# Attentional factorization machine scoring over sparse embeddings with a linear term

A Trainium2 kernel in raw Bass, and a series of changes to it. Each change is traced through the code, then its result is given.

The batch is cut into `QUADS` quads of four 128-row tiles, and each engine runs its own program over quads and fields, ordered by explicit semaphores. Most embedding rows are gathered by DMA; the four fields in `LOOK` are fetched on TensorE by multiplying one-hot chunk selectors in `onehot` with `look_parts`, a table that ScalarE and VectorE split into a high and a low part. VectorE forms the pair products in `ring`, 16 pairs to a group. TensorE applies the attention and final weights into `first`, `sums_s` and `sums_f`, and ScalarE does the ReLU, most copies out of PSUM and the exponentials of a softmax with its maximum subtracted. Up to eight groups make a bank, which is transposed in `back` (the last bank's finals in `first[1]`) and moved home to `score` and `final`; the last bank of each quad but the last is finished during the next quad.

## The inputs

The reference program's inputs, by name, type and shape:

~~~text
r_dense: float32 [2048, 13]
r_sparse: int32 [2048, 26]
L0_rec_embed_tables: float32 [26, 12500, 32]
L0_rec_att_w_w: float32 [32, 8]
L0_rec_att_w_b: float32 [8]
L0_rec_att_d_w: float32 [8, 1]
L0_rec_att_d_b: float32 [1]
L0_rec_fin_w: float32 [45, 1]
L0_rec_fin_b: float32 [1]
~~~

## The kernel

This version passes the check below. Parts that the changes do not touch are left out, as marked.

~~~python
from contextlib import ExitStack
import concourse.bass as bass
from concourse import mybir
P = 128
G = 4
COL_TILES = 4
PAIRS_C = 4
PAIRS_G = COL_TILES * PAIRS_C
TILE = P // COL_TILES
GROUPS_B = 8
ROWS_G = P // GROUPS_B
PAIRS_B = GROUPS_B * PAIRS_G
RING = 4
HIDDEN = 6
BATCH = 4
ROWS_SP = 32
SP_FIELD = 24
TILES_SP = (1, 2, 2, 1)
PLACED = 2
SP_PLACE = 21
SP_FIRST = 13
LOOK = (3, 9, 15, 19)
CHUNKS = 7
CHUNK_ROWS = 14
PART_ROWS = CHUNKS * CHUNK_ROWS
CHUNK_DT = mybir.dt.float16
PARTS = 2
HALVES = (slice(0, 4), slice(4, 7))
TILE_FIELDS = (1, 2, 4, 5, 6, 8, 9, 10, 11, 13, 14, 16, 18, 20, 22)
TILE_FIELDS_LAST = tuple(range(1, 13))
ONEHOTS = 3
CHUNK_BLOCKS = 4
CHUNK_FIELDS = {0: 1, 1: 6, 2: 11, 3: 17}
SPLIT_FIELD = {2: 4, 3: 8}
DMA_SCRATCH = 8192
DIRECT_LAST = 21
FINALS_HOME_FIELD, LATE_EXP_FIELD, LATE_SUMS_FIELD = 2, 3, 5
FIRST_FIELDS = 13
def layout(n_fields, n_dense):
    at, cols = 0, {}
    for name, width in (("offset", n_fields), ("w", TILE), ("fin", GROUPS_B * TILE), ("d", 2 * TILE), ("bias_a", 1),
                        ("bias_s", 1), ("dense_w", n_dense), ("fin_b", 1), ("ident", P),
                        ("look_chunk", CHUNKS), ("look_row", CHUNK_ROWS)):
        cols[name] = slice(at, at + width)
        at += width
    return cols, at
def attention_fm(nc, dense, sparse, tables, params, look_index, sp_index, chunk_numbers, out):
    f32, i32, f32r = mybir.dt.float32, mybir.dt.int32, mybir.dt.float32r
    ALU, ACT, AX = mybir.AluOpType, mybir.ActivationFunctionType, mybir.AxisListType
    B, F = sparse.shape
    assert P * CHUNKS <= 2 ** 11
    V, D = tables.shape[1:]
    N_DENSE = dense.shape[1]
    T = B // P
    QUADS = T // G
    PAIRS = F * (F - 1) // 2
    GROUPS = -(-PAIRS // PAIRS_G)
    BANKS = -(-GROUPS // GROUPS_B)
    FULL = BANKS - 1
    LAST = PAIRS - (GROUPS - 1) * PAIRS_G
    LAST_C = -(-LAST // COL_TILES)
    EARLY_PAIRS = FULL * PAIRS_B
    END_GROUPS = GROUPS - FULL * GROUPS_B
    WIDTH = (GROUPS - 1) * PAIRS_G + LAST_C * COL_TILES
    COPIES = F - 1
    LOOKS = len(LOOK)
    assert P * PART_ROWS >= V and P * PART_ROWS - V <= V and LOOK[-1] < F - 1 and CHUNK_ROWS * D <= PAIRS_C * P
    TILES_Q = LOOKS * G
    TILES = QUADS * TILES_Q
    assert len(TILE_FIELDS) + 1 == TILES_Q and len(TILE_FIELDS_LAST) == TILES_Q - G and CHUNK_BLOCKS == LOOKS
    def place_of(tile):
        return tile // TILES_Q, tile % TILES_Q // G, tile % G
    def tiles_beside(q, f):
        if f == 0:
            return list(range(G)) if q == 0 else []
        at = G + q * TILES_Q
        fields = TILE_FIELDS + (F,) if q < QUADS - 1 else TILE_FIELDS_LAST
        return [at + k for k, beside in enumerate(fields) if beside == f and at + k < TILES]
    for q in range(QUADS):
        for f in range(1, F):
            for tile in tiles_beside(q, f):
                of, n, g = place_of(tile)
                assert f + 1 < LOOK[n] if of == q else of == q + 1 and LOOK[n] < f
    SHARED_LAST = next(f for f in range(F) if f * (f + 1) // 2 >= (GROUPS_B + 1) * PAIRS_G) - 3
    look_bank, shared_through = [], []
    for q in range(QUADS):
        for f in range(F + 1):
            for tile in tiles_beside(q, f):
                look_bank.append(1 if f <= SHARED_LAST and look_bank and look_bank[-1] == 0 else 0)
        shared_through.append(max(tile for tile in range(len(look_bank)) if look_bank[tile]) + 1)
    def taken_before(tile):
        return max([t + 1 for t in range(tile) if look_bank[t] == look_bank[tile]], default=0)
    def gathers_of(f):
        if f in LOOK:
            return 0
        return G - PLACED if f == SP_FIELD else G
    PLACED_COLS = slice((G - PLACED) * D, G * D)
# ... lines 98 to 107 left out
    PIECES = len(pieces)
    def pieces_before_field(f):
        return sum(1 for piece in pieces if piece[0] < f)
    def pieces_through_group(g):
        return sum(1 for piece in pieces if piece[1] < (g + 1) * PAIRS_G)
    def groups_of(f):
        first, end = f * (f - 1) // 2 // PAIRS_G, f * (f + 1) // 2 // PAIRS_G
        return list(range(first, GROUPS if f == F - 1 else end)) if f else []
# ... lines 116 to 119 left out
    BATCHES = len(batch_ends)
    def batches_through_group(gr):
        return 1 + sum(1 for end in batch_ends if end < gr)
    def place(gr):
        return gr % BATCH * 2 + gr % GROUPS_B // BATCH
    EARLY_FIELD = 1 + next(f for f in range(F) if FULL * GROUPS_B in groups_of(f))
    assert EARLY_FIELD < F - 1
    def pairs_c(gr):
        return PAIRS_C if gr < GROUPS - 1 else LAST_C
    def turned_by_dve(q, f):
        return f == F - 1 or q == QUADS - 1 and f >= DIRECT_LAST
# ... lines 131 to 133 left out
    with ctx:
        def sb(name, shape, dt=f32):
            return ctx.enter_context(nc.sbuf_tensor(name, shape, dt))
        def psum(name, shape):
            return ctx.enter_context(nc.psum_tensor(name, shape, f32))
        def sem(name):
            return ctx.enter_context(nc.semaphore(name))
# ... lines 141 to 148 left out
        sp_rows = sb("sp_rows", [T, P], i32)
        look_parts = sb("look_parts", [P, LOOKS, CHUNKS, PARTS, CHUNK_ROWS * D], f32r)
        index = sb("index", [QUADS * LOOKS * G, P], i32)
        index_chunk = sb("index_chunk", [QUADS * LOOKS * G, P], CHUNK_DT)
        spread = sb("spread", [QUADS * LOOKS * G, G], CHUNK_DT)
        chunk_of = sb("chunk_of", [P, CHUNK_BLOCKS, G * P], CHUNK_DT)
        look_id = sb("look_id", [P, LOOKS, T])
        look_part = sb("look_part", [P, LOOKS, T])
        look_chunk = sb("look_chunk", [P, LOOKS, T])
        look_i = sb("look_i", [P, LOOKS, T])
        look_mask = sb("look_mask", [P, LOOKS, T, CHUNK_ROWS])
        onehot = sb("onehot", [P, ONEHOTS, CHUNKS, P], f32r)
        look_masked = sb("look_masked", [P, D, CHUNK_ROWS])
        emb_t = sb("emb_t", [P, COPIES, P])
        ring = sb("ring", [P, RING, PAIRS_C, COL_TILES, P])
        hidden = sb("hidden", [P, HIDDEN, PAIRS_C * P])
        shared = sb("shared", [P, 2 * PAIRS_C * P + 2 * G * WIDTH])
        second_s, second_f = (shared[:, i * PAIRS_C * P:(i + 1) * PAIRS_C * P] for i in range(2))
        score, final = (shared[:, 2 * PAIRS_C * P + i * G * WIDTH:2 * PAIRS_C * P + (i + 1) * G * WIDTH].rearrange(
# ... lines 168 to 198 left out
        first = [psum(f"first{i}", [P, PAIRS_C * P]) for i in range(2)]
        sums_s = psum("sums_s", [P, PAIRS_C * P])
        sums_f = psum("sums_f", [P, PAIRS_C * P])
        back = psum("back", [P, PAIRS_C, P])
        back_end = first[1][:].rearrange("p (c b) -> p c b", b=P)
        assert GROUPS % 2 == 1
        looked_own = psum("looked_own", [P, PAIRS_C * P])
        looked_rows = [bank[:, 0:CHUNK_ROWS * D] for bank in (looked_own[:], back[:].rearrange("p c b -> p (c b)"))]
        chunk_first = first[0][:, 0:G * P]
        chunk_here = [turned[i][:, 2, 0:CHUNKS] for i in range(2)]
        ids_first_in = sem("ids_first_in")
        ids_in = sem("ids_in")
        offsets_in = sem("offsets_in")
        par_in = sem("par_in")
        feats_in = sem("feats_in")
        rows_steps = sem("rows_steps")
        rows_first_ready = sem("rows_first_ready")
        rows_ready = sem("rows_ready")
        sp_ids_in = sem("sp_ids_in")
        sp_steps = sem("sp_steps")
        sp_rows_ready = sem("sp_rows_ready")
        sp_gathered = [sem(f"sp_gathered{i}") for i in range(sum(TILES_SP))]
        placed_gathered = sem("placed_gathered")
        placed = sem("placed")
        gathered = [sem(f"gathered{f}") for f in range(F)]
        transposed = sem("transposed")
        turned_made = sem("turned_made")
        look_table_in = [sem(f"look_table_in{n}") for n in range(len(LOOK))]
        look_table_first_in = sem("look_table_first_in")
        look_high_made = [sem(f"look_high_made{n}") for n in range(len(LOOK))]
        look_low_made = [sem(f"look_low_made{n}") for n in range(len(LOOK))]
        spread_made = sem("spread_made")
        chunk_first_spread = sem("chunk_first_spread")
        index_in = sem("index_in")
        index_steps = sem("index_steps")
        index_chunk_made = sem("index_chunk_made")
        chunk_numbers_home = sem("chunk_numbers_home")
        chunk_of_first_in = sem("chunk_of_first_in")
        chunk_of_in = [sem(f"chunk_of_in{i}") for i in range(CHUNK_BLOCKS)]
# ... lines 238 to 276 left out
        def scores_in_bank(places):
            return back[:].rearrange("p c (e g j) -> p e g c j", g=G, j=COL_TILES)[:, places]
        def finals_in_bank(places, bank):
            return bank.rearrange("p c (j e g) -> p e g c j", e=GROUPS_B, g=G)[:, places]
        every = slice(0, GROUPS_B)
# ... lines 282 to 284 left out
        def pairs_of(tile, gr, n):
            cut = tile[:, :, gr * PAIRS_G:(gr + n) * PAIRS_G]
            return cut.rearrange("p g (e c j) -> p e g c j", c=PAIRS_C, j=COL_TILES)
        def chunk_numbers_of(block, n=1):
            rows = chunk_numbers[block:block + n].rearrange("k x -> (k x)").unsqueeze(0)
            return rows.broadcast_to((P, n * G * P))
        def ends_early_bank(q, gr):
            return q == QUADS - 1 and gr == FULL * GROUPS_B - 1
        block = ctx.enter_context(nc.Block())
        @block.sync
        def _(sp):
            by_tile = sparse.rearrange("(p t) f -> p t f", t=T)
            sp.dma_start(ids[:, 0:G], by_tile[:, 0:G]).then_inc(ids_first_in, 16)
            sp.dma_start(ids[:, G:], by_tile[:, G:]).then_inc(ids_in, 16)
            sp.dma_start(index[:], look_index).then_inc(index_in, 16)
            sp.dma_start(sp_ids[:], sp_index).then_inc(sp_ids_in, 16)
            stacked = tables.rearrange("f v d -> (f v) d")
            def load_table(n):
                rows_n = stacked[LOOK[n] * V:LOOK[n] * V + P * PART_ROWS].rearrange(
                    "(p c i) d -> p c (i d)", p=P, c=CHUNKS)
                if n == 0:
                    sp.dma_start(raw[n][:, HALVES[0]], rows_n[:, HALVES[0]]).then_inc(look_table_first_in, 16)
                    sp.dma_start(raw[n][:, HALVES[1]], rows_n[:, HALVES[1]]).then_inc(look_table_in[n], 16)
                else:
                    sp.dma_start(raw[n], rows_n).then_inc(look_table_in[n], 16)
            load_table(0)
            load_table(1)
            sp.wait_ge(sp_rows_ready, 1)
            tiles = 0
            for q in range(QUADS):
                for i in range(PLACED - TILES_SP[q], PLACED):
                    t = q * G + G - PLACED + i
                    for p in range(0, P, ROWS_SP):
                        if tiles == 0 and p == P // 4:
                            sp.wait_ge(look_low_made[0], len(HALVES))
                            load_table(2)
                        if tiles == 0 and p == P // 2:
                            sp.wait_ge(linear_steps, 3)
                            sp.wait_ge(look_low_made[1], len(HALVES))
                            load_table(3)
                        _, at = nc.values_load_multi_w_load_instructions(
                            sp_rows[t:t + 1, p:p + ROWS_SP], engines=(mybir.EngineType.SP,), min_val=0,
                            max_val=F * V - 1, skip_runtime_bounds_check_because="rows are clamped to their table")
                        for k in range(ROWS_SP):
                            sp.dma_start(emb_placed[p + k:p + k + 1, q, i * D:(i + 1) * D],
                                         stacked[bass.ds(at[k], 1), :]).then_inc(sp_gathered[tiles], 16)
                    tiles += 1
            sp.wait_ge(prob_done, 1)
            sp.dma_start(out.rearrange("(p t) -> p t", t=T), prob[:]).then_inc(stored, 16)
            sp.wait_ge(stored, 16)
        @block.gpsimd
        def _(pool):
# ... lines 337 to 362 left out
        def _(pe):
# ... lines 364 to 366 left out
            d_sel = par[:, cols["d"]].rearrange("p (e r) -> p e r", e=2)
            pe.wait_ge(par_in, 16)
            pe.wait_ge(spread_made, 1)
            pe.wait_ge(index_chunk_made, 1)
            for g in range(G):
                row = spread[:, g:g + 1].broadcast_to((QUADS * LOOKS * G, P))
                mm = nc.tensor.matmul(chunk_first[:, g * P:(g + 1) * P], row, index_chunk[:], start=True, stop=True)
            mm.then_inc(chunk_first_spread, 1)
            for q in range(QUADS):
                def look_up(tile):
                    of, n, g = place_of(tile)
                    made = (look_high_made[n], look_low_made[n])
                    pe.wait_ge(onehot_made, tile + 1)
                    if taken_before(tile):
                        pe.wait_ge(look_masked_done, taken_before(tile))
                    if look_bank[tile] and q:
                        pe.wait_ge(score_end_done, q)
                    for k in range(PARTS):
                        for c in range(CHUNKS):
                            if of == 0 and g == 0 and c in (HALVES[0].start, HALVES[1].start):
                                pe.wait_ge(made[k], 1 if c == 0 else 2)
                            mm = nc.tensor.matmul(looked_rows[look_bank[tile]], onehot[:, tile % ONEHOTS, c, :],
                                                  look_parts[:, n, c, k, :], start=c == 0 and k == 0,
                                                  stop=c == CHUNKS - 1 and k == PARTS - 1)
                    mm.then_inc(looked, 1)
                def beside(f):
                    for tile in tiles_beside(q, f):
                        look_up(tile)
                def first_products(gr):
                    pe.wait_ge(pieces_done, q * PIECES + pieces_through_group(gr))
                    if gr >= 2:
                        pe.wait_ge(relu_done, q * GROUPS + (gr - 1))
                    if gr == 1 and q:
                        pe.wait_ge(final_done, q * BANKS)
                    n = pairs_c(gr)
                    for j in range(COL_TILES):
                        mm = nc.tensor.matmul(first[gr % 2][j * TILE:(j + 1) * TILE, 0:n * P], w,
                                              ring[:, gr % RING, 0:n, j, :], start=True, stop=True)
                    mm.then_inc(first_done, 1)
                def final_products(gr):
                    n, e = gr // GROUPS_B, gr % GROUPS_B
                    if e == 0 and n:
                        pe.wait_ge(second_f_done, q * FULL + n)
                    row = fin[:, place(gr), :]
                    for j in range(COL_TILES):
                        mm = nc.tensor.matmul(sums_f[j * TILE:(j + 1) * TILE, 0:pairs_c(gr) * P], row,
                                              ring[:, gr % RING, 0:pairs_c(gr), j, :], start=e == 0,
                                              stop=e == GROUPS_B - 1 or gr >= GROUPS - 2, skip_group_check=True)
                    mm.then_inc(finals_done, 1)
                def score_products(batch):
                    first_gr, end = batch_ends[batch - 1] + 1 if batch else 0, batch_ends[batch]
                    n = first_gr // GROUPS_B
                    pe.wait_ge(relu_done, q * GROUPS + (end + 1))
                    if first_gr % GROUPS_B == 0 and n:
                        pe.wait_ge(second_s_done, q * BANKS + n)
                    for gr in range(first_gr, end + 1):
                        tile, half = place(gr) // 2, place(gr) % 2
# ... lines 424 to 428 left out
                def finals_back(n):
                    if n < FULL:
                        pe.wait_ge(second_f_done, q * FULL + (n + 1))
                        if n:
                            pe.wait_ge(score_done, q * FULL + n)
                        else:
                            pe.wait_ge(look_masked_done, shared_through[q])
                    else:
                        pe.wait_ge(second_f_end_done, q + 1)
                    home = back if n < FULL else back_end
                    for c in range(PAIRS_C):
                        mm = nc.tensor.transpose(home[:, c, :], second_f[:, c * P:(c + 1) * P], ident)
                    mm.then_inc(back_f_done, 1)
                def scores_back(n):
                    pe.wait_ge(second_s_done, q * BANKS + (n + 1))
                    if n < FULL:
                        pe.wait_ge(final_done, q * BANKS + (n + 1))
                    for c in range(PAIRS_C):
                        mm = nc.tensor.transpose(back[:, c, :], second_s[:, c * P:(c + 1) * P], ident)
                    mm.then_inc(back_s_done, 1)
# ... lines 449 to 481 left out
        def _(act):
            act.dma_start(par[:, cols["offset"]], params[:, cols["offset"]]).then_inc(offsets_in, 16)
            rest = slice(cols["offset"].stop, params.shape[1])
            act.dma_start(par[:, rest], params[:, rest]).then_inc(par_in, 16)
            act.dma_start(feats[:], dense.rearrange("(p t) n -> p t n", t=T)).then_inc(feats_in, 16)
            act.wait_ge(index_chunk_made, 1)
            act.dma_start(chunk_numbers.rearrange("k (r p) -> (k r) p", p=P), index_chunk[:]
                          ).then_inc(chunk_numbers_home, 16)
            def make_high(n, part):
                act.wait_ge(look_table_first_in if n == 0 and part == 0 else look_table_in[n], 16)
                nc.scalar.activation(look_parts[:, n, HALVES[part], 0, :], raw[n][:, HALVES[part]], ACT.Copy
                                     ).then_inc(look_high_made[n], 1)
            make_high(0, 0)
            make_high(0, 1)
            act.wait_ge(chunk_numbers_home, 16)
            act.dma_start(chunk_of[:, 1:].rearrange("p n b -> p (n b)"), chunk_numbers_of(1, LOOKS - 1)
                          ).then_inc(chunk_of_first_in, 16)
            act.wait_ge(par_in, 16)
            make_high(1, 0)
            make_high(1, 1)
            for q in range(QUADS):
                def relu_group(gr):
                    act.wait_ge(first_done, q * GROUPS + (gr + 1))
                    if gr >= HIDDEN:
                        act.wait_ge(scores_done, q * BATCHES + batches_through_group(gr - HIDDEN))
                    cut = slice(0, pairs_c(gr) * P)
                    nc.scalar.activation(hidden[:, gr % HIDDEN, cut], first[gr % 2][:, cut], ACT.Relu,
                                         bias=par[:, cols["bias_a"]]).then_inc(relu_done, 1)
                def copy_finals(n):
                    act.wait_ge(finals_done, q * GROUPS + (n + 1) * GROUPS_B)
                    if n:
                        act.wait_ge(back_f_done, q * BANKS + n)
                    nc.scalar.activation(second_f[:], sums_f[:], ACT.Copy).then_inc(second_f_done, 1)
                def copy_scores(n):
                    act.wait_ge(scores_done, q * BATCHES + batches_through_group(min((n + 1) * GROUPS_B, GROUPS) - 1))
                    if n:
                        act.wait_ge(back_s_done, q * BANKS + n)
                    nc.scalar.activation(second_s[:], sums_s[:], ACT.Identity,
                                         bias=par[:, cols["bias_s"]]).then_inc(second_s_done, 1)
                def exponentiate_late(of):
                    act.wait_ge(max_done, of + 1)
                    for g in range(G):
                        nc.scalar.activation(expd[:, g, EARLY_PAIRS:], score[:, g, EARLY_PAIRS:PAIRS], ACT.Exp,
                                             bias=neg_max[:, g:g + 1],
                                             accum_out=late[:, 0, g:g + 1]).then_inc(late_exp_done, 1)
                        if g == 1:
                            act.wait_ge(rise_done, of + 1)
                            nc.scalar.activation(fade[:], rise[:], ACT.Exp).then_inc(fade_done, 1)
                def finals_home(n, of=q):
                    act.wait_ge(back_f_done, of * BANKS + (n + 1))
                    whole = GROUPS_B if n < FULL else END_GROUPS - 1
                    mv = nc.scalar.activation(pairs_of(final, n * GROUPS_B, whole),
                                              finals_in_bank(every, back[:]) if n < FULL else finals_in_bank(end_whole, back_end), ACT.Copy)
                    if n == FULL:
                        end = final[:, :, (GROUPS - 1) * PAIRS_G:].rearrange("p g (c j) -> p g c j", j=COL_TILES)
                        mv = nc.scalar.activation(end, finals_in_bank(end_last, back_end)[:, 0, :, 0:LAST_C, :], ACT.Copy)
                    mv.then_inc(final_done, 1)
                def scores_home(n):
                    act.wait_ge(back_s_done, q * BANKS + (n + 1))
                    nc.scalar.activation(pairs_of(score, n * GROUPS_B, GROUPS_B), scores_in_bank(every),
                                         ACT.Copy).then_inc(score_done, 1)
                def exponentiate_early():
                    act.wait_ge(early_max_done, q + 1)
                    for g in range(G):
                        nc.scalar.activation(expd[:, g, 0:EARLY_PAIRS], score[:, g, 0:EARLY_PAIRS], ACT.Exp,
                                             bias=neg_max_early[:, g:g + 1],
                                             accum_out=early[:, 0, g:g + 1]).then_inc(early_exp_done, 1)
                def place_rows():
                    act.wait_ge(placed_gathered, (QUADS * PLACED - sum(TILES_SP)) * 16)
                    for i in range(sum(TILES_SP[:q]), sum(TILES_SP[:q + 1])):
                        act.wait_ge(sp_gathered[i], P * 16)
                    nc.scalar.activation(emb[:, SP_FIELD, PLACED_COLS], emb_placed[:, q, :], ACT.Copy
                                         ).then_inc(placed, 1)
                def load_chunks(n):
                    block = (q + 1) * LOOKS + n
                    if block < QUADS * LOOKS:
                        act.wait_ge(onehot_made, (block - LOOKS + 1) * G)
                        act.dma_start(chunk_of[:, n], chunk_numbers_of(block)).then_inc(chunk_of_in[n], 16)
                def copy_turned(f):
                    if (q, f) in copies:
                        act.wait_ge(transposed, q * F + (f + 1))
                        if q or f > 1:
                            act.wait_ge(pieces_done, q * PIECES + pieces_before_field(2 if f == 2 else f - 1))
                        nc.scalar.activation(turned[f % 2][:, 0, :], emb_t[:, f, :], ACT.Copy).then_inc(turned_made, 1)
                copy_turned(1)
                for f in range(1, F):
                    if f == SP_PLACE:
                        place_rows()
                    copy_turned(f + 1)
                    if q and f == FINALS_HOME_FIELD:
                        finals_home(FULL, q - 1)
                    if q and f == LATE_EXP_FIELD:
                        exponentiate_late(q - 1)
                    for n in range(LOOKS):
                        if f == CHUNK_FIELDS[n]:
                            load_chunks(n)
                    if q == 0:
                        for n in range(2, LOOKS):
                            for part in range(len(HALVES)):
                                if f == SPLIT_FIELD[n] - 1:
                                    make_high(n, part)
                    done = groups_of(f)
                    for gr in done:
                        relu_group(gr)
                        if gr == done[-1] and f == EARLY_FIELD:
                            exponentiate_early()
                        if gr % GROUPS_B == GROUPS_B - 1:
                            copy_finals(gr // GROUPS_B)
                        if gr and gr % GROUPS_B == 0 and not ends_early_bank(q, gr - 1):
                            finals_home(gr // GROUPS_B - 1)
                            copy_scores(gr // GROUPS_B - 1)
                            scores_home(gr // GROUPS_B - 1)
                        if ends_early_bank(q, gr):
                            copy_scores(FULL - 1)
                            finals_home(FULL - 1)
                            scores_home(FULL - 1)
                copy_scores(FULL)
                if q < QUADS - 1:
                    act.wait_ge(finals_done, (q + 1) * GROUPS)
                    act.wait_ge(back_f_done, q * BANKS + FULL)
                    nc.scalar.activation(second_f[:], sums_f[:], ACT.Copy).then_inc(second_f_end_done, 1)
                else:
                    finals_home(FULL)
                    exponentiate_late(q)
            act.wait_ge(logit_done, 1)
            nc.scalar.activation(decay[:], logit[:], ACT.Exp, scale=-1.0).then_inc(decay_done, 1)
        @block.vector
        def _(dve):
            dve.wait_ge(ids_first_in, 16)
            nc.vector.tensor_scalar(clamped[:, 0:G, 0:FIRST_FIELDS], ids[:, 0:G, 0:FIRST_FIELDS], float(-V), float(V - 1),
                                    ALU.max, ALU.min).then_inc(rows_steps, 1)
            dve.wait_ge(rows_steps, 1)
            nc.vector.tensor_scalar(wrap[:, 0:G, 0:FIRST_FIELDS], clamped[:, 0:G, 0:FIRST_FIELDS], 0.0, float(V),
# ... lines 615 to 618 left out
            dve.wait_ge(par_in, 16)
            nc.vector.tensor_copy(spread[:], par[0:QUADS * LOOKS * G, cols["ident"]][:, 0:G]).then_inc(spread_made, 1)
            dve.wait_ge(index_in, 16)
            nc.vector.tensor_scalar(index_clamped[:], index[:], float(-V), float(V - 1), ALU.max, ALU.min
# ... lines 623 to 642 left out
            nc.vector.scalar_tensor_tensor(sp_rows[:], sp_clamped[:], float(SP_FIELD * V), sp_wrap[:], ALU.add, ALU.add
                                           ).then_inc(sp_rows_ready, 1)
            def make_onehot(tile, f):
                of, n, g = place_of(tile)
                numbers, here = chunk_of[:, n, g * P:(g + 1) * P], chunk_here[f % 2]
                if of == 0 and n == 0:
                    dve.wait_ge(chunk_first_spread, 1)
                    numbers, here = chunk_first[:, g * P:(g + 1) * P], par[:, cols["look_chunk"]]
                elif of == 0:
                    dve.wait_ge(chunk_of_first_in, 16)
                else:
                    dve.wait_ge(chunk_of_in[n], of * 16)
                if tile >= ONEHOTS:
                    dve.wait_ge(looked, tile - ONEHOTS + 1)
                shape = (P, CHUNKS, P)
                nc.vector.tensor_tensor(onehot[:, tile % ONEHOTS], numbers.unsqueeze(1).broadcast_to(shape),
                                        here.unsqueeze(2).broadcast_to(shape), ALU.is_equal).then_inc(onehot_made, 1)
            def make_low(n, part):
                dve.wait_ge(look_high_made[n], part + 1)
                nc.vector.tensor_tensor(look_parts[:, n, HALVES[part], 1, :], raw[n][:, HALVES[part]],
                                        look_parts[:, n, HALVES[part], 0, :], ALU.subtract).then_inc(look_low_made[n], 1)
            make_onehot(0, 0)
            make_onehot(1, 0)
            make_low(0, 0)
            make_low(0, 1)
            make_onehot(2, 0)
            dve.wait_ge(rows_first_ready, 1)
            dve.wait_ge(ids_in, 16)
            nc.vector.tensor_scalar(clamped[:], ids[:], float(-V), float(V - 1), ALU.max, ALU.min).then_inc(rows_steps, 1)
            dve.wait_ge(rows_steps, 3)
            nc.vector.tensor_scalar(wrap, clamped[:], 0.0, float(V), ALU.is_lt, ALU.mult).then_inc(rows_steps, 1)
            dve.wait_ge(offsets_in, 16)
# ... lines 675 to 679 left out
            for n, f in enumerate(LOOK):
                made = n * 4
                nc.vector.tensor_tensor(look_id[:, n, :], clamped[:, :, f], wrap[:, :, f], ALU.add
                                        ).then_inc(look_id_steps, 1)
                dve.wait_ge(look_id_steps, made + 1)
                nc.vector.tensor_scalar(look_part[:, n, :], look_id[:, n, :], 1.0 / CHUNK_ROWS,
                                        -0.5 * (CHUNK_ROWS - 1) / CHUNK_ROWS, ALU.mult, ALU.add
                                        ).then_inc(look_id_steps, 1)
                dve.wait_ge(look_id_steps, made + 2)
                nc.vector.tensor_scalar(look_chunk[:, n, :], look_part[:, n, :], 2.0 ** 23, -2.0 ** 23,
                                        ALU.add, ALU.add).then_inc(look_id_steps, 1)
                dve.wait_ge(look_id_steps, made + 3)
                nc.vector.scalar_tensor_tensor(look_i[:, n, :], look_chunk[:, n, :], float(-CHUNK_ROWS),
                                               look_id[:, n, :], ALU.mult, ALU.add).then_inc(look_id_steps, 1)
            dve.wait_ge(look_id_steps, 4 * LOOKS)
            rows_of = par[:, cols["look_row"]].unsqueeze(1).broadcast_to((P, LOOKS * T, CHUNK_ROWS))
            i_of = look_i[:].rearrange("p n t -> p (n t)").unsqueeze(2).broadcast_to((P, LOOKS * T, CHUNK_ROWS))
            nc.vector.tensor_tensor(look_mask[:].rearrange("p n t i -> p (n t) i"), rows_of, i_of, ALU.is_equal
                                    ).then_inc(look_mask_made, 1)
            for here in chunk_here:
                nc.vector.tensor_copy(here, par[:, cols["look_chunk"]]).then_inc(chunk_here_made, 1)
            dve.wait_ge(look_mask_made, 1)
            dve.wait_ge(chunk_here_made, 2)
            dve.wait_ge(feats_in, 16)
            dense_w = par[:, cols["dense_w"]].unsqueeze(1).broadcast_to((P, T, N_DENSE))
            nc.vector.tensor_tensor(feats_w[:], feats[:], dense_w, ALU.mult).then_inc(linear_steps, 1)
# ... lines 706 to 709 left out
            for q in range(QUADS):
                def turn_field(f):
                    if f in LOOK:
                        dve.wait_ge(look_summed, q * TILES_Q + (LOOK.index(f) + 1) * G)
                    if gathers_of(f):
                        dve.wait_ge(gathered[f], (q + 1) * (16 * gathers_of(f)))
# ... lines 716 to 723 left out
                def take_looked(tile):
                    of, n, g = place_of(tile)
                    dve.wait_ge(looked, tile + 1)
                    if tile:
                        dve.wait_ge(look_summed, tile)
                    mask = look_mask[:, n, of * G + g:of * G + g + 1, :].broadcast_to((P, D, CHUNK_ROWS))
                    nc.vector.tensor_tensor(look_masked[:], looked_rows[look_bank[tile]].rearrange("p (i d) -> p d i", d=D), mask,
                                            ALU.mult).then_inc(look_masked_done, 1)
                    dve.wait_ge(look_masked_done, tile + 1)
                    nc.vector.tensor_reduce(emb[:, LOOK[n], g * D:(g + 1) * D], look_masked[:], AX.X, ALU.add
                                            ).then_inc(look_summed, 1)
                def pair_products(f, a, b):
                    gr, at = a // PAIRS_G, a % PAIRS_G
                    i = a - f * (f - 1) // 2
                    n = b - a
                    if q == 0 and at == 0 and gr in raw_group.values():
                        dve.wait_ge(look_low_made[max(n for n in raw_group if raw_group[n] == gr)], len(HALVES))
                    if at == 0 and gr >= RING:
                        dve.wait_ge(finals_done, q * GROUPS + (gr - RING + 1))
                    slot = ring[:, gr % RING].rearrange("p c j b -> p (c j) b")
                    nc.vector.tensor_tensor(slot[:, at:at + n, :], emb_t[:, i:i + n, :],
                                            turned[f % 2][:, 0, :].unsqueeze(1).broadcast_to((P, n, P)),
                                            ALU.mult).then_inc(pieces_done, 1)
                def late_maximum(of):
                    dve.wait_ge(back_s_done, (of + 1) * BANKS)
                    nc.vector.tensor_copy(pairs_of(score, FULL * GROUPS_B, END_GROUPS - 1),
# ... lines 750 to 758 left out
                    dve.wait_ge(max_done, of + 1)
                    nc.vector.tensor_tensor(rise[:], neg_max[:], neg_max_early[:], ALU.subtract).then_inc(rise_done, 1)
                def late_sums(of):
                    dve.wait_ge(final_done, (of + 1) * BANKS)
# ... lines 763 to 839 left out
                else:
# ... lines 841 to 844 left out
                    late_sums(q)
            dve.wait_ge(pooled_done, QUADS)
            dve.wait_ge(linear_steps, 3)
            nc.vector.tensor_tensor(logit[:], pooled[:], linear_b[:], ALU.add).then_inc(logit_done, 1)
# ... lines 849 to 852 left out
def lay_out_params(att_w, att_b, att_d, att_d_b, fin_w, fin_b, n_fields, vocab):
    import numpy as np
    D, H = att_w.shape
# ... lines 856 to 881 left out
def kernel(r_dense, r_sparse, L0_rec_embed_tables, L0_rec_att_w_w, L0_rec_att_w_b, L0_rec_att_d_w,
# ... lines 883 to 901 left out
    args = [nc.dram_tensor(name, a.shape, mybir.dt.from_np(a.dtype), kind="ExternalInput").ap()
            for name, a in arrays.items()]
    chunk_numbers = nc.dram_tensor("chunk_numbers", (arrays["dense"].shape[0] // (P * G) * len(LOOK), G * P),
                                   CHUNK_DT, kind="Internal").ap()
    out = nc.dram_tensor("out", (arrays["dense"].shape[0],), mybir.dt.float32, kind="ExternalOutput").ap()
# ... lines 907 to 909 left out
~~~

## The check

Each version is built for the chip and then run in the instruction-level simulator with its race detector on. The run must end, and the outputs must be finite and agree with the reference within bounds. A version can fail by a data race (a PSUM bank conflict among them), a semaphore race, a deadlock, NaN or inf, wrong values, a read of memory that it has not written, or a refusal by the build. The simulator fills memory that was never written with NaN and refuses most reads of bytes that still belong to an earlier tile.

## Change 1, to the kernel above

~~~diff
--- before.py
+++ after.py
@@ -205,6 +205,7 @@
         looked_own = psum("looked_own", [P, PAIRS_C * P])
         looked_rows = [bank[:, 0:CHUNK_ROWS * D] for bank in (looked_own[:], back[:].rearrange("p c b -> p (c b)"))]
         chunk_first = first[0][:, 0:G * P]
+        raw_copy = [bank[:, 0:CHUNK_ROWS * D] for bank in (sums_s, first[1])]
         chunk_here = [turned[i][:, 2, 0:CHUNKS] for i in range(2)]
         ids_first_in = sem("ids_first_in")
         ids_in = sem("ids_in")
@@ -225,6 +226,7 @@
         turned_made = sem("turned_made")
         look_table_in = [sem(f"look_table_in{n}") for n in range(len(LOOK))]
         look_table_first_in = sem("look_table_first_in")
+        look_raw_copied = sem("look_raw_copied")
         look_high_made = [sem(f"look_high_made{n}") for n in range(len(LOOK))]
         look_low_made = [sem(f"look_low_made{n}") for n in range(len(LOOK))]
         spread_made = sem("spread_made")
@@ -316,11 +318,11 @@
                     t = q * G + G - PLACED + i
                     for p in range(0, P, ROWS_SP):
                         if tiles == 0 and p == P // 4:
-                            sp.wait_ge(look_low_made[0], len(HALVES))
+                            sp.wait_ge(look_low_made[0], CHUNKS)
                             load_table(2)
                         if tiles == 0 and p == P // 2:
                             sp.wait_ge(linear_steps, 3)
-                            sp.wait_ge(look_low_made[1], len(HALVES))
+                            sp.wait_ge(look_low_made[1], CHUNKS)
                             load_table(3)
                         _, at = nc.values_load_multi_w_load_instructions(
                             sp_rows[t:t + 1, p:p + ROWS_SP], engines=(mybir.EngineType.SP,), min_val=0,
@@ -375,7 +377,6 @@
             for q in range(QUADS):
                 def look_up(tile):
                     of, n, g = place_of(tile)
-                    made = (look_high_made[n], look_low_made[n])
                     pe.wait_ge(onehot_made, tile + 1)
                     if taken_before(tile):
                         pe.wait_ge(look_masked_done, taken_before(tile))
@@ -383,8 +384,10 @@
                         pe.wait_ge(score_end_done, q)
                     for k in range(PARTS):
                         for c in range(CHUNKS):
-                            if of == 0 and g == 0 and c in (HALVES[0].start, HALVES[1].start):
-                                pe.wait_ge(made[k], 1 if c == 0 else 2)
+                            if of == 0 and g == 0 and k == 0 and c in (HALVES[0].start, HALVES[1].start):
+                                pe.wait_ge(look_high_made[n], 1 if c == 0 else 2)
+                            if of == 0 and g == 0 and k == 1:
+                                pe.wait_ge(look_low_made[n], c + 1)
                             mm = nc.tensor.matmul(looked_rows[look_bank[tile]], onehot[:, tile % ONEHOTS, c, :],
                                                   look_parts[:, n, c, k, :], start=c == 0 and k == 0,
                                                   stop=c == CHUNKS - 1 and k == PARTS - 1)
@@ -491,6 +494,11 @@
                 act.wait_ge(look_table_first_in if n == 0 and part == 0 else look_table_in[n], 16)
                 nc.scalar.activation(look_parts[:, n, HALVES[part], 0, :], raw[n][:, HALVES[part]], ACT.Copy
                                      ).then_inc(look_high_made[n], 1)
+                for c in range(HALVES[part].start, HALVES[part].stop):
+                    copy = n * CHUNKS + c
+                    if copy >= 2:
+                        act.wait_ge(look_low_made[(copy - 2) // CHUNKS], (copy - 2) % CHUNKS + 1)
+                    nc.scalar.activation(raw_copy[copy % 2], raw[n][:, c], ACT.Copy).then_inc(look_raw_copied, 1)
             make_high(0, 0)
             make_high(0, 1)
             act.wait_ge(chunk_numbers_home, 16)
@@ -659,10 +667,11 @@
                                         here.unsqueeze(2).broadcast_to(shape), ALU.is_equal).then_inc(onehot_made, 1)
             def make_low(n, part):
                 dve.wait_ge(look_high_made[n], part + 1)
-                nc.vector.tensor_tensor(look_parts[:, n, HALVES[part], 1, :], raw[n][:, HALVES[part]],
-                                        look_parts[:, n, HALVES[part], 0, :], ALU.subtract).then_inc(look_low_made[n], 1)
-            make_onehot(0, 0)
-            make_onehot(1, 0)
+                for c in range(HALVES[part].start, HALVES[part].stop):
+                    copy = n * CHUNKS + c
+                    dve.wait_ge(look_raw_copied, copy + 1)
+                    nc.vector.tensor_tensor(look_parts[:, n, c, 1, :], raw_copy[copy % 2],
+                                            look_parts[:, n, c, 0, :], ALU.subtract).then_inc(look_low_made[n], 1)
             make_low(0, 0)
             make_low(0, 1)
             make_onehot(2, 0)
@@ -737,7 +746,7 @@
                     i = a - f * (f - 1) // 2
                     n = b - a
                     if q == 0 and at == 0 and gr in raw_group.values():
-                        dve.wait_ge(look_low_made[max(n for n in raw_group if raw_group[n] == gr)], len(HALVES))
+                        dve.wait_ge(look_low_made[max(n for n in raw_group if raw_group[n] == gr)], CHUNKS)
                     if at == 0 and gr >= RING:
                         dve.wait_ge(finals_done, q * GROUPS + (gr - RING + 1))
                     slot = ring[:, gr % RING].rearrange("p c j b -> p (c j) b")
~~~

The change has ScalarE copy each chunk of `raw` into PSUM through `raw_copy`, makes `make_low` subtract chunk by chunk with `look_low_made` counted per chunk, and removes the calls `make_onehot(0, 0)` and `make_onehot(1, 0)`. Two things are to be checked: whether `sums_s` and `first[1]` are free of other use while `raw_copy` lives there, and whether `onehot` and `onehot_made` match what `look_up` expects for every tile.

`first_products` waits for `pieces_done` before it touches `first[1]`, and `score_products` waits for `relu_done`. `pieces_done` is raised by `pair_products`, inside VectorE's quad loop, which follows `make_low(0, 0)` and `make_low(0, 1)`. While table 0 is copied, the two banks have no other user.

`make_onehot(tile, f)` writes slot `tile % ONEHOTS`, with `ONEHOTS` 3, and adds one to `onehot_made`. `look_up(tile)` waits for `tile + 1` and reads the same slot, so the count names the right slot only if tiles are made from 0 upward. VectorE now runs `make_low(0, 0)`, `make_low(0, 1)`, then `make_onehot(2, 0)`: the first increment belongs to slot 2.

TensorE in `look_up(0)` waits for 1 and gets it from tile 2. `look_high_made[0]` is already 2, since `make_low(0, 1)` waited for that. It issues the matmul on `onehot[:, 0, 0, :]`. Tile 3 cannot have filled slot 0, because its `make_onehot` waits for `looked` at 1, which follows the last matmul of `look_up(0)`. TensorE reads bytes of `onehot` that nobody wrote.

Verdict: it reads memory that it has not written, or goes out of bounds.

Result: the version read memory that it had not written, or went out of bounds.

~~~text
RuntimeError: Attempt to read data for sbuf tensor onehot (id: 25) accessed memory that's uninitialized
~~~

## Change 2, to the kernel above

~~~diff
--- before.py
+++ after.py
@@ -568,10 +568,6 @@
                     if f == SP_PLACE:
                         place_rows()
                     copy_turned(f + 1)
-                    if q and f == FINALS_HOME_FIELD:
-                        finals_home(FULL, q - 1)
-                    if q and f == LATE_EXP_FIELD:
-                        exponentiate_late(q - 1)
                     for n in range(LOOKS):
                         if f == CHUNK_FIELDS[n]:
                             load_chunks(n)
@@ -587,7 +583,7 @@
                             exponentiate_early()
                         if gr % GROUPS_B == GROUPS_B - 1:
                             copy_finals(gr // GROUPS_B)
-                        if gr and gr % GROUPS_B == 0 and not ends_early_bank(q, gr - 1):
+                        if gr and gr % GROUPS_B == 0:
                             finals_home(gr // GROUPS_B - 1)
                             copy_scores(gr // GROUPS_B - 1)
                             scores_home(gr // GROUPS_B - 1)
~~~

The change removes the calls `finals_home(FULL, q - 1)` and `exponentiate_late(q - 1)` from ScalarE's field loop, and drops the `ends_early_bank` condition from the branch that moves a bank home. Two things are to be checked: whether `final_done` and `late_exp_done` reach every count waited for across quads, and whether each bank of the last quad goes through `copy_scores`, `finals_home` and `scores_home` exactly once.

Each call of `finals_home` adds one to `final_done`. The loop over groups calls it for banks 0 to `FULL - 1`, so quad 0 brings the count to `FULL`; its last bank was moved by `finals_home(FULL, q - 1)` in quad 1. `BANKS` is `FULL + 1`, and `late_sums(of)` waits for `(of + 1) * BANKS`. For quad 0 the count is one short.

`LATE_SUMS_FIELD` is 5, so VectorE stops there in quad 1. The next raise would be `finals_home(0)` of quad 1, at group 8, which closes in field 17. ScalarE gets there only through `copy_turned`, which waits for `transposed`, and `relu_group(8)`, which needs `first_done` and through it `pieces_done` from VectorE's later products. VectorE waits for ScalarE and ScalarE for VectorE. TensorE's `first_products(1)`, for the group that closes in field 8, asks for the same missing count.

`ends_early_bank` is true only in the last quad, at group `FULL * GROUPS_B - 1`. Without the condition, the next group moves bank `FULL - 1` home again, a second fault. Quad 1 never ends, so it is not reached.

Verdict: it deadlocks.

Result: the version deadlocked.

~~~text
DeadlockException: Deadlock detected!
simulate(): machine quiescent with 37 timeline(s) still parked — deadlock:
  Core 0: DVE waits for ACT, ACT waits for DVE.
  Core 0: DVE is stuck at I-9903 (EventSemaphore, just before kernel.py:764): final_done (Sem190) is 2 and must be >= 3. ACT I-9016 (Activation, kernel.py:533) would add 1, but comes 40 instructions after I-8951, where ACT is stuck; 7 more instructions would add to it.
  Core 0: ACT is stuck at I-8951 (EventSemaphore, just before kernel.py:565): transposed (Sem145) is 33 and must be >= 34. DVE I-9925 (StreamTranspose
~~~

## Change 3, to the kernel above

~~~diff
--- before.py
+++ after.py
@@ -67,17 +67,17 @@
     assert P * PART_ROWS >= V and P * PART_ROWS - V <= V and LOOK[-1] < F - 1 and CHUNK_ROWS * D <= PAIRS_C * P
     TILES_Q = LOOKS * G
     TILES = QUADS * TILES_Q
-    assert len(TILE_FIELDS) + 1 == TILES_Q and len(TILE_FIELDS_LAST) == TILES_Q - G and CHUNK_BLOCKS == LOOKS
+    assert len(TILE_FIELDS) + 1 == TILES_Q and CHUNK_BLOCKS == LOOKS
     def place_of(tile):
         return tile // TILES_Q, tile % TILES_Q // G, tile % G
     def tiles_beside(q, f):
         if f == 0:
             return list(range(G)) if q == 0 else []
         at = G + q * TILES_Q
-        fields = TILE_FIELDS + (F,) if q < QUADS - 1 else TILE_FIELDS_LAST
+        fields = TILE_FIELDS + (F,)
         return [at + k for k, beside in enumerate(fields) if beside == f and at + k < TILES]
     for q in range(QUADS):
-        for f in range(1, F):
+        for f in TILE_FIELDS:
             for tile in tiles_beside(q, f):
                 of, n, g = place_of(tile)
                 assert f + 1 < LOOK[n] if of == q else of == q + 1 and LOOK[n] < f
~~~

The change gives the last quad the look-up fields `TILE_FIELDS + (F,)` in place of `TILE_FIELDS_LAST`, and narrows the build-time assertions accordingly. Two things are to be checked: whether every tile left for the last quad is looked up and summed before `turn_field` needs its field, and whether the resulting `look_bank` and `shared_through` keep look-ups in `back` apart from `finals_back(0)`.

With four quads, one per entry of `TILES_SP`, the last has `at` = 52, and `at + k < TILES` keeps k from 0 to 11. Tiles 52 to 55, for field 9, fall beside fields 1, 2, 4, 5; tiles 56 to 59, for field 15, beside 6, 8, 9, 10; tiles 60 to 63, for field 19, beside 11, 13, 14, 16. The assertion still visits every one of these fields, and `f + 1 < LOOK[n]` reads 6 < 9, 11 < 15 and 17 < 19 at the tightest. `turn_field` waits for `look_summed` at 56, 60 and 64, counts whose tiles sit at least three fields earlier. Tiles 48 to 51 stay in quad 2.

`SHARED_LAST` is 17 - 3 = 14. From tile 52 the banks run 1, 0, 1, 0, up to tile 62 beside field 14 in bank 1, and tile 63 in `looked_own`. `shared_through[3]` is 63, so `finals_back(0)` waits until tile 62 has been read out of `back`. It also waits for `copy_finals(0)`, behind group 7, which closes in field 16. The look-ups into `back` wait for `score_end_done` at 3, so both neighbours are kept apart.

Verdict: it passes the check.

Result: the version passed the check.

## Change 4, to the kernel above

~~~diff
--- before.py
+++ after.py
@@ -205,6 +205,7 @@
         looked_own = psum("looked_own", [P, PAIRS_C * P])
         looked_rows = [bank[:, 0:CHUNK_ROWS * D] for bank in (looked_own[:], back[:].rearrange("p c b -> p (c b)"))]
         chunk_first = first[0][:, 0:G * P]
+        raw_copy = [bank[:, 0:CHUNK_ROWS * D] for bank in (sums_s, first[1])]
         chunk_here = [turned[i][:, 2, 0:CHUNKS] for i in range(2)]
         ids_first_in = sem("ids_first_in")
         ids_in = sem("ids_in")
@@ -225,6 +226,7 @@
         turned_made = sem("turned_made")
         look_table_in = [sem(f"look_table_in{n}") for n in range(len(LOOK))]
         look_table_first_in = sem("look_table_first_in")
+        look_raw_copied = sem("look_raw_copied")
         look_high_made = [sem(f"look_high_made{n}") for n in range(len(LOOK))]
         look_low_made = [sem(f"look_low_made{n}") for n in range(len(LOOK))]
         spread_made = sem("spread_made")
@@ -316,7 +318,7 @@
                     t = q * G + G - PLACED + i
                     for p in range(0, P, ROWS_SP):
                         if tiles == 0 and p == P // 4:
-                            sp.wait_ge(look_low_made[0], len(HALVES))
+                            sp.wait_ge(look_low_made[0], CHUNKS)
                             load_table(2)
                         if tiles == 0 and p == P // 2:
                             sp.wait_ge(linear_steps, 3)
@@ -491,14 +493,22 @@
                 act.wait_ge(look_table_first_in if n == 0 and part == 0 else look_table_in[n], 16)
                 nc.scalar.activation(look_parts[:, n, HALVES[part], 0, :], raw[n][:, HALVES[part]], ACT.Copy
                                      ).then_inc(look_high_made[n], 1)
+            def copy_raw(n):
+                for c in range(CHUNKS):
+                    copy = n * CHUNKS + c
+                    if copy >= 2:
+                        act.wait_ge(look_low_made[(copy - 2) // CHUNKS], (copy - 2) % CHUNKS + 1)
+                    nc.scalar.activation(raw_copy[copy % 2], raw[n][:, c], ACT.Copy).then_inc(look_raw_copied, 1)
             make_high(0, 0)
             make_high(0, 1)
+            copy_raw(0)
             act.wait_ge(chunk_numbers_home, 16)
             act.dma_start(chunk_of[:, 1:].rearrange("p n b -> p (n b)"), chunk_numbers_of(1, LOOKS - 1)
                           ).then_inc(chunk_of_first_in, 16)
             act.wait_ge(par_in, 16)
             make_high(1, 0)
             make_high(1, 1)
+            copy_raw(1)
             for q in range(QUADS):
                 def relu_group(gr):
                     act.wait_ge(first_done, q * GROUPS + (gr + 1))
@@ -580,6 +590,8 @@
                             for part in range(len(HALVES)):
                                 if f == SPLIT_FIELD[n] - 1:
                                     make_high(n, part)
+                            if f == SPLIT_FIELD[n] - 1:
+                                copy_raw(n)
                     done = groups_of(f)
                     for gr in done:
                         relu_group(gr)
@@ -659,8 +671,11 @@
                                         here.unsqueeze(2).broadcast_to(shape), ALU.is_equal).then_inc(onehot_made, 1)
             def make_low(n, part):
                 dve.wait_ge(look_high_made[n], part + 1)
-                nc.vector.tensor_tensor(look_parts[:, n, HALVES[part], 1, :], raw[n][:, HALVES[part]],
-                                        look_parts[:, n, HALVES[part], 0, :], ALU.subtract).then_inc(look_low_made[n], 1)
+                for c in range(HALVES[part].start, HALVES[part].stop):
+                    copy = n * CHUNKS + c
+                    dve.wait_ge(look_raw_copied, copy + 1)
+                    nc.vector.tensor_tensor(look_parts[:, n, c, 1, :], raw_copy[copy % 2],
+                                            look_parts[:, n, c, 0, :], ALU.subtract).then_inc(look_low_made[n], 1)
             make_onehot(0, 0)
             make_onehot(1, 0)
             make_low(0, 0)
@@ -737,7 +752,7 @@
                     i = a - f * (f - 1) // 2
                     n = b - a
                     if q == 0 and at == 0 and gr in raw_group.values():
-                        dve.wait_ge(look_low_made[max(n for n in raw_group if raw_group[n] == gr)], len(HALVES))
+                        dve.wait_ge(look_low_made[max(n for n in raw_group if raw_group[n] == gr)], CHUNKS)
                     if at == 0 and gr >= RING:
                         dve.wait_ge(finals_done, q * GROUPS + (gr - RING + 1))
                     slot = ring[:, gr % RING].rearrange("p c j b -> p (c j) b")
~~~

The change adds `copy_raw`, which copies chunks of `raw` into PSUM, and makes `make_low` subtract from those copies chunk by chunk, raising `look_low_made` once per chunk. Two things are to be checked: whether the `look_low_made` counts awaited in `look_up` cover every low chunk its matmuls read, and whether the `look_low_made[1]` wait before `load_table(3)` covers every read of the bytes that load overwrites.

`make_low` now adds one to `look_low_made[n]` after each of 7 chunks. In `look_up`, for `k == 1`, TensorE waits only at `c == 0`, for 1, and at `c == 4`, for 2, by `pe.wait_ge(made[k], 1 if c == 0 else 2)`. Those numbers stood for halves. Now 1 covers chunk 0 alone and 2 covers chunks 0 and 1.

For tile 0 the `k == 0` matmuls need `onehot_made` and `look_high_made[0]`, and neither waits for a low chunk. At count 1 TensorE issues chunks 0 to 3 with no wait between them, while VectorE still has to subtract chunk 1. At count 2 it issues chunks 4 to 6, although ScalarE's copies 4 to 6 themselves wait for `look_low_made[0]` at 3, 4 and 5. TensorE reads `look_parts[:, 0, c, 1, :]` before VectorE has written it.

`load_table(3)` still waits for `look_low_made[1]` at 2, which leaves up to five chunks of `raw[1]` uncopied, but the load writes `shared`, not `raw[1]`, so this is no second fault. That wait is met later: copy 7, the first of table 1, waits for `look_low_made[0]` at 6.

Verdict: it reads memory that it has not written, or goes out of bounds.

Result: the version read memory that it had not written, or went out of bounds.

~~~text
RuntimeError: Attempt to read data for sbuf tensor look_parts (id: 15) accessed memory that's uninitialized
~~~
